# A change to a kernel

A Trainium2 kernel in raw Bass. Each change is traced through the code before it is run; then its result is given, and at the end why.

## The inputs

From the reference program:

~~~python
kernel_name = 'mk_conv_preact_d2_conv_nchw8_r2_1a1ac5'
~~~

The reference program's inputs, by name, type and shape:

~~~text
x: float32 [2, 8, 256, 512]
L0_conv_Wq: float32 [8, 256, 256]
L0_conv_bq: float32 [8, 256]
L0_conv_q_conv_w: float32 [8, 8, 1, 7]
L0_conv_q_conv_b: float32 [8]
L0_conv_Wk: float32 [8, 256, 256]
L0_conv_bk: float32 [8, 256]
L0_conv_k_conv_w: float32 [8, 8, 1, 7]
L0_conv_k_conv_b: float32 [8]
L0_conv_Wv: float32 [8, 256, 256]
L0_conv_bv: float32 [8, 256]
L0_conv_v_conv_w: float32 [8, 8, 1, 7]
L0_conv_v_conv_b: float32 [8]
L0_conv_Wo: float32 [8, 256, 256]
L0_conv_bo: float32 [8, 256]
L0_conv_o_conv_w: float32 [8, 8, 1, 1]
L0_conv_o_conv_b: float32 [8]
L1_conv_weight: float32 [8, 8, 3, 3]
L1_conv_bias: float32 [8]
~~~

## The kernel

This version passes the check below. Parts that the changes do not touch are left out, as marked.

~~~python
import math
from contextlib import ExitStack
import numpy as np
import concourse.bass as bass
from concourse import mybir
FP32 = mybir.dt.float32
BF16 = mybir.dt.bfloat16
ALU = mybir.AluOpType
ACT = mybir.ActivationFunctionType
AX = mybir.AxisListType
B, C, F, W = 2, 8, 256, 512
P = 128
HEADS = 8
DH = F // HEADS
GROUPS = 4
CPG = C // GROUPS
FH = F // P
QKV = 3 * F
TAPS = 7
PAD = TAPS // 2
KW = P // (C // 2)
OW = KW - TAPS + 1
# ... lines 23 to 26 left out
OR = KR - 3
BLOCKS = -(-F // OR)
def sphere_taps():
    polar = np.linspace(1.0 / (2 * F), 1.0 - 1.0 / (2 * F), F) * np.pi
    sin_p, cos_p = np.sin(polar), np.cos(polar)
    scale = np.pi / F
# ... lines 33 to 88 left out
CHUNK = 32
# ... lines 90 to 102 left out
def constants():
    cos, sin = rope_tables()
    part = np.arange(P)
# ... lines 106 to 122 left out
    def sem(name):
        return ctx.enter_context(nc.semaphore(name))
    return sb, ps, sem
def used(n):
    return not isinstance(n, int) or n > 0
QK_ROWS = 3 * DH
# ... lines 129 to 141 stand in the diff
        GT = CPG * FH
        XT = C * FH
        HALVES, QUAD = 2, C // 2
        CHUNKS_X = W // P
        XW = P + 2 * PAD
        TOTAL = B * WINDOWS
        GROUPS_X = B * CHUNKS_X
        PART = QKV // 2
        OC = C * OW
        VR = OC // 2
        xs = [q0_space[:].bitcast(FP32)[:, s * GT * W:(s + 1) * GT * W].rearrange("p (t w) -> p t w", t=GT) for s in range(2)]
        raw = [k0_space[:].bitcast(FP32)[:, s * XT * XW:(s + 1) * XT * XW].rearrange("p (t w) -> p t w", t=XT) for s in range(2)]
        xhl = [sb(f"f_xhl{s}", [P, 2, XT, XW], BF16) for s in range(2)]
        xh, xl = ([t[:, part] for t in xhl] for part in range(2))
        spare = [t.bitcast(FP32)[:, 0:GT * W].rearrange("p (t w) -> p t w", t=GT)
                 for t in (k0_space[:, 2 * XT * XW:], xhl[1][:].rearrange("p a t w -> p (a t w)"))]
# ... lines 158 to 165 stand in the diff
        turned = sb("f_turned", [P, 2, 2 * C, OW])
        vout = [sb(f"f_vout{s}", [VR, 2, F]) for s in range(2)]
        bias = [sb(f"f_bias{half}", [P, QKV]) for half in range(HALVES)]
        edge = sb("f_edge", [P, 2])
        band = sb("f_band", [P, HALVES, 3, OC])
        band_h = sb("f_band_h", [P, HALVES, 3, OC], BF16)
# ... lines 172 to 174 left out
        qk_bias = sb("f_qk_bias", [P, 3, 2 * C])
        qk_bias_parts = sb("f_qk_bias_parts", [P, 3, 2 * C], BF16)
        bias_rows = sb("f_bias_rows", [P, 2, C, OW], BF16)
# ... lines 178 to 185 left out
        shift = sb("f_shift", [P, B * GROUPS])
        rstd = sb("f_rstd", [P, B * GROUPS])
        ones = sb("f_ones", [P, P])
        acc = [ps(f"f_acc{half}", [P, 2, 512]) for half in range(HALVES)]
        acc_qk = ps("f_acc_qk", [P, 2, 512])
        acc_v = ps("f_acc_v", [P, 2, F])
        sums = ps("f_sums", [P, B, 2, GROUPS])
        x_in = [sem(f"f_x_in{s}") for s in range(4)]
        raw_in = [sem(f"f_raw_in{s}") for s in range(2)]
        w_in = [sem(f"f_w_in{s}") for s in range(4)]
        const_in = sem("f_const_in")
        edge_in = sem("f_edge_in")
        band_in = sem("f_band_in")
        bias_in = sem("f_bias_in")
        ones_set = sem("f_ones_set")
        padded = sem("f_padded")
        tile_stats = sem("f_tile_stats")
        group_stats = sem("f_group_stats")
        stat_sums = sem("f_stat_sums")
        moments = sem("f_moments")
# ... lines 206 to 212 stand in the diff
        bias_placed = sem("f_bias_placed")
        xn_done = sem("f_xn_done")
        xh_done = sem("f_xh_done")
        xl_done = sem("f_xl_done")
# ... lines 217 to 221 left out
        yh_done = sem("f_yh_done")
        yl_done = sem("f_yl_done")
# ... lines 224 to 230 left out
        ql_done = sem("f_ql_done")
        q_stored = [sem(f"f_q_stored{s}") for s in range(2)]
        NCONST = 3
# ... lines 234 to 239 stand in the diff
            return n // WINDOWS, n % WINDOWS, n // PER
        def chunk_columns(k):
            return (PAD, 0, XW - PAD) if k == 0 else (0, P * k - PAD, min(XW, W - P * k + PAD))
        def first(j):
            return min(j % PER * OW, P - OW)
# ... lines 245 to 248 left out
        KINDS = (None, 1, 0)
# ... lines 250 to 255 left out
        def valid(g):
            to, frm, cols = chunk_columns(g % CHUNKS_X)
            return slice(to, to + cols)
        def stat_space(k):
            return (xs + spare)[k] if k < GROUPS else xs[k % 2]
        def stat_landed(k):
            return (x_in[k], 16) if k < GROUPS else (x_in[k % 2], 16 * (k // 2))
        def stores_of_v(m, s):
            return sum(2 * QUAD if repeated(k % WINDOWS) else 2 for k in range(s, m, 2))
        def norm_slot(n):
# ... lines 266 to 286 stand in the diff
                sp.wait_ge(v_kept, m + 1)
                for mh in range(2):
                    if skip:
                        for c in range(QUAD):
                            sp.dma_start(V[b, mh * QUAD + c, column(j) + skip:column(j) + OW],
                                         vout[m % 2][c * OW + skip:(c + 1) * OW, mh, :]).then_inc(v_stored[m % 2], 16)
                    else:
                        sp.dma_start(V[b, mh * QUAD:(mh + 1) * QUAD, column(j):column(j) + OW], vout[m % 2][:, mh, :]).then_inc(v_stored[m % 2], 16)
            def store_q(g):
                b, k = g // CHUNKS_X, g % CHUNKS_X
                sp.wait_ge(qh_done, PER * (g + 1))
                sp.wait_ge(ql_done, PER * (g + 1))
                for part in range(2):
                    for a in range(2):
                        for kf in range(FH):
# ... lines 302 to 310 stand in the diff
                for c in range(QUAD):
                    sp.dma_start(bias[half][c * KW:(c + 1) * KW], T["b_qkv"][half * QUAD + c:half * QUAD + c + 1].broadcast_to([KW, QKV])).then_inc(bias_in, 16)
            sp.dma_start(qk_bias[:, 0, :], T["qkv_conv_b"][0:2].rearrange("(a n) c -> a (n c)", a=1).broadcast_to([P, 2 * C])).then_inc(bias_in, 16)
# ... lines 314 to 334 stand in the diff
                    store_v(n - 2)
                if n >= 3 and (n - 2) % PER == PER - 1:
                    store_q((n - 2) // PER)
                if n == Q_FROM:
# ... lines 339 to 350 stand in the diff
                sp.wait_ge(q_stored[s], 16 * STORES * GROUPS_X // 2)
        @block.tensor
        def _(pe):
            def group_sums(b):
                pe.wait_ge(group_stats, GROUPS * (b + 1))
                at = slice(b * GROUPS, (b + 1) * GROUPS)
# ... lines 357 to 361 left out
            def projection(n, half):
                b, j, g = place(n)
                if n % PER == 0:
# ... lines 365 to 372 stand in the diff
                for part in range(2):
                    cols = slice(part * PART, (part + 1) * PART)
                    for f in range(FH):
                        for t, (xx, ww) in enumerate(((xh, wh), (xh, wl), (xl, wh))):
                            for c in range(QUAD):
                                last = nc.tensor.matmul(acc[half][c * KW:(c + 1) * KW, part, 0:PART],
# ... lines 379 to 381 left out
            def convolution(i):
                s, tiled = i % 2, i < len(KINDS)
                if i == 0:
                    pe.wait_ge(bias_placed, 4)
                    pe.wait_ge(band_lo, 2)
                pe.wait_ge(yl_done, 2 * (i + 1))
                if tiled and i:
                    pe.wait_ge(tiled_qk, i)
                if not tiled:
                    pe.wait_ge(preset_qk, i - len(KINDS) + 1)
                for a in range(2):
                    for kf in range(FH):
                        out = acc_qk[:, a, kf * OC:(kf + 1) * OC]
                        loose = not (tiled and kf == 0)
                        feat = slice((a * FH + kf) * P, (a * FH + kf + 1) * P)
                        if tiled:
                            nc.tensor.matmul(out, ones16[:], bias_rows[:, a].rearrange("p c w -> p (c w)"), start=kf == 0, stop=False, skip_group_check=kf == 1)
                        for half in range(HALVES):
                            nc.tensor.matmul(out, yh[half][s][:, feat], band_h[:, half, a, :], start=False, stop=False, skip_group_check=loose)
                            nc.tensor.matmul(out, yh[half][s][:, feat], band_l[:, half, a, :], start=False, stop=False, skip_group_check=loose)
                            last = nc.tensor.matmul(out, yl[half][s][:, feat], band_h[:, half, a, :], start=False, stop=half == 1, skip_group_check=loose)
                last.then_inc(qk_full, 1)
                if tiled and i:
                    pe.wait_ge(tiled_v, 2 * i)
                if not tiled:
                    pe.wait_ge(preset_v, i - len(KINDS) + 1)
                for mh in range(2):
                    loose = not (tiled and mh == 0)
                    rows = slice(mh * VR, (mh + 1) * VR)
                    for half in range(HALVES):
                        nc.tensor.matmul(acc_v[0:VR, mh, :], band_h[:, half, 2, rows], yh[half][s][:, 2 * F:], start=tiled and mh == half == 0, stop=False, skip_group_check=loose)
                        nc.tensor.matmul(acc_v[0:VR, mh, :], band_h[:, half, 2, rows], yl[half][s][:, 2 * F:], start=False, stop=False, skip_group_check=loose)
                        last = nc.tensor.matmul(acc_v[0:VR, mh, :], band_l[:, half, 2, rows], yh[half][s][:, 2 * F:], start=False, stop=half == 1, skip_group_check=loose)
                last.then_inc(v_full, 1)
# ... lines 416 to 426 stand in the diff
                    group_spread(1)
                if n:
                    convolution(turn(n - 1))
            convolution(turn(TOTAL - 1))
        @block.vector
        def _(v):
            def tile_stat(k, t):
                if t == 0:
                    v.wait_ge(*stat_landed(k))
                nc.vector.bn_stats(stats[:, k, 6 * t:6 * t + 6], stat_space(k)[:, t, :]).then_inc(tile_stats, 1)
            def aggregate(b):
                v.wait_ge(tile_stats, GROUPS * GT * (b + 1))
                for k in range(b * GROUPS, (b + 1) * GROUPS):
                    nc.vector.bn_aggr(mv[:, k, :], stats[:, k, :]).then_inc(group_stats, 1)
            def spread(b):
                at = slice(b * GROUPS, (b + 1) * GROUPS)
                v.wait_ge(stat_sums, 2 * b + 1)
                v.wait_ge(group_stats, GROUPS * (b + 1))
                nc.vector.tensor_copy(small[:, b, 0, :], sums[:, b, 0, :]).then_inc(moments, 1)
                nc.vector.tensor_tensor(small[:, b, 1, :], mv[:, at, 0], sums[:, b, 0, :], ALU.subtract).then_inc(moments, 1)
                v.wait_ge(moments, 7 * b + 2)
                nc.vector.tensor_tensor(small[:, b, 2, :], small[:, b, 1, :], small[:, b, 1, :], ALU.mult).then_inc(moments, 1)
# ... lines 449 to 451 left out
            def scales(b):
# ... lines 453 to 456 left out
                nc.vector.tensor_tensor(small[:, b, 5, :], small[:, b, 0, :], rstd[:, at], ALU.mult).then_inc(moments, 1)
                v.wait_ge(moments, 7 * b + 6)
                nc.vector.tensor_scalar(shift[:, at], small[:, b, 5, :], -1.0, None, ALU.mult).then_inc(moments, 1)
            def x_low(g, k):
                v.wait_ge(xh_done, GROUPS * g + k + 1)
                at, cols = slice(k * GT, (k + 1) * GT), valid(g)
# ... lines 463 to 482 stand in the diff
                v.wait_ge(qk_full, turn(m) + 1)
                if m == 0:
                    v.wait_ge(const_in, 16 * NCONST)
                if m >= 2:
                    v.wait_ge(ql_done, m - 1)
                nc.vector.tensor_tensor(straight[m % 2][:], acc_qk[:, :, 0:2 * OC].rearrange("p a (m w) -> p a m w", w=OW),
                                        cos[:, at].unsqueeze(1).unsqueeze(1).broadcast_to([P, 2, 2 * C, OW]), ALU.mult).then_inc(qk_read, 1)
                if m:
                    v.wait_ge(roped, m)
                for e in range(2):
                    nc.vector.tensor_tensor(turned[:, :, (1 - e) * C:(2 - e) * C, :],
                                            acc_qk[:, :, e * OC:(e + 1) * OC].rearrange("p a (m w) -> p a m w", w=OW),
                                            sin[e][:, at].unsqueeze(1).unsqueeze(1).broadcast_to([P, 2, C, OW]), ALU.mult).then_inc(qk_read, 1)
            for k in range(GROUPS):
                for t in range(GT):
                    tile_stat(k, t)
            aggregate(0)
# ... lines 500 to 532 stand in the diff
                        y_low(n, half)
                if n:
                    rope_products(n - 1)
                if STAT_FIRST <= n < STAT_AGGR:
# ... lines 537 to 544 left out
                if n == STAT_AGGR + 5:
                    scales(1)
                if n < TOTAL and norm_slot(n):
                    x_low(*norm_slot(n))
        @block.scalar
# ... lines 550 to 556 stand in the diff
            def x_high(g, k):
                b, s, kg = g // CHUNKS_X, g % 2, g // CHUNKS_X * GROUPS + k
# ... lines 559 to 564 stand in the diff
                nc.scalar.activation(raw[s][:, at, cols], raw[s][:, at, cols], ACT.Identity, bias=shift[:, kg:kg + 1],
                                     scale=rstd[:, kg:kg + 1]).then_inc(xn_done, 1)
                act.wait_ge(xn_done, GROUPS * g + k + 1)
                nc.scalar.activation(xh[s][:, at, cols], raw[s][:, at, cols], ACT.Copy).then_inc(xh_done, 1)
            def y_high(n, half):
# ... lines 570 to 583 stand in the diff
                if e is None:
                    nc.scalar.activation(inner_qk[:], acc_qk[:, :, 0:2 * OC].rearrange("p a (m w) -> p a m w", w=OW)[:, :, :, PAD], ACT.Copy).then_inc(tiled_qk, 1)
                else:
                    nc.scalar.activation(edge_qk[e][:], acc_qk[:, :, 0:2 * OC], ACT.Copy).then_inc(tiled_qk, 1)
            def tile_v(i):
                e = KINDS[i]
                act.wait_ge(v_full, i + 1)
                for mh in range(2):
                    nc.scalar.activation(all_v[2 if e is None else e][:, mh, :], acc_v[0:VR, mh, :], ACT.Identity, bias=v_bias[:, mh:mh + 1]).then_inc(tiled_v, 1)
            def place_qk(n):
# ... lines 594 to 596 left out
                else:
                    act.wait_ge(tiled_qk, len(KINDS))
                to = acc_qk[:, :, 0:2 * OC]
                if e is None:
                    nc.scalar.activation(to.rearrange("p a (m w) -> p a m w", w=OW), inner_qk[:].unsqueeze(3).broadcast_to([P, 2, 2 * C, OW]),
                                         ACT.Copy).then_inc(preset_qk, 1)
                else:
                    nc.scalar.activation(to, edge_qk[e][:], ACT.Copy).then_inc(preset_qk, 1)
            def place_v(n):
# ... lines 606 to 608 left out
                else:
                    act.wait_ge(tiled_v, 2 * len(KINDS))
                nc.scalar.activation(acc_v[0:VR], all_v[2 if e is None else e][:], ACT.Copy).then_inc(preset_v, 1)
            def q_high(m):
# ... lines 613 to 616 left out
                at = slice(first(j) + repeated(j), first(j) + OW)
                nc.scalar.activation(qout[g % 2][0][:, :, :, at], straight[m % 2][:, :, :, repeated(j):], ACT.Copy).then_inc(qh_done, 1)
            def keep_v(m):
                act.wait_ge(v_full, turn(m) + 1)
# ... lines 621 to 650 stand in the diff
                    deviation(1)
                if n < TOTAL and norm_slot(n):
                    x_high(*norm_slot(n))
                if 1 <= n <= TOTAL:
# ... lines 655 to 659 left out
        def _(pool):
            def clear_pad(g):
                if g >= 2:
                    pool.wait_ge(acc_full, 2 * PER * (g - 1))
                if g == CHUNKS_X - 1:
                    pool.wait_ge(tile_stats, GT * GROUPS)
                at = slice(0, PAD) if g % CHUNKS_X == 0 else slice(XW - PAD, XW)
                nc.gpsimd.memset(xhl[g % 2][:, :, :, at], 0.0).then_inc(padded, 1)
            def q_low(m):
# ... lines 669 to 671 left out
                nc.gpsimd.tensor_tensor(qout[g % 2][1][:, :, :, at], straight[m % 2][:, :, :, repeated(j):], qout[g % 2][0][:, :, :, at],
                                        ALU.subtract).then_inc(ql_done, 1)
            def rope_sum(m):
                pool.wait_ge(qk_read, 3 * (m + 1))
                nc.gpsimd.tensor_tensor(straight[m % 2][:].rearrange("p a m w -> p (a m w)"), straight[m % 2][:].rearrange("p a m w -> p (a m w)"),
                                        turned[:].rearrange("p a m w -> p (a m w)"), ALU.add).then_inc(roped, 1)
            nc.gpsimd.memset(ones[:], 1.0 / P).then_inc(ones_set, 1)
# ... lines 679 to 687 stand in the diff
                if 1 <= n <= TOTAL:
                    rope_sum(n - 1)
                g = n // PER + 1
                if n % PER == 1 and g < GROUPS_X and g % CHUNKS_X in (0, CHUNKS_X - 1):
                    clear_pad(g)
def attend(nc, T, QK, V, Z, mixing, q0, k0, qk0_in):
    with ExitStack() as ctx:
        sb, ps, sem = allocators(nc, ctx)
        wmix, bmix, group, slot, side, centre, w_side, w_centre = mixing
        QT = W // P
        STEPS = HEADS * QT
        UNITS = B * C
        PAIR = B * CHANNELS
        QUAD = P // DH
# ... lines 702 to 739 left out
        qk_in = [qk0_in, [sem(f"a_qk_in1{part}") for part in range(2)]]
# ... lines 741 to 760 left out
        z_stored = [sem(f"a_z_stored{s}") for s in range(FH)]
# ... lines 762 to 770 left out
        def dve_lows(n, g):
            return DVE_LOWS * n + QUAD * (g + 1) // EVERY
        def pool_lows(n, g):
            return STEPS * n + QUAD * (g + 1) - dve_lows(n, g)
        SPLIT = STEPS
        TURN = SPLIT + 3
# ... lines 777 to 784 stand in the diff
            for t, f in ops:
                at[t].append(f)
            for slot in at:
# ... lines 788 to 793 left out
        def sets(first, emit):
            return [(STEPS * n + first + QUAD * g, lambda n=n, g=g: emit(n, g)) for n in range(UNITS) for g in range(SETS)]
        def quads(first, emit):
            return [(STEPS * n + first + QUAD * QT * m, lambda n=n, m=m: emit(n, m)) for n in range(UNITS) for m in range(SETS // QT)]
        def units(first, emit):
            return [(STEPS * n + first, lambda n=n: emit(n)) for n in range(UNITS)]
# ... lines 800 to 807 stand in the diff
            sp.dma_start(ident[:], T["ident"]).then_inc(const_in, 16)
            def load_qk(i, s, part):
                if i:
                    sp.wait_ge(col_full, STEPS * (PAIR * (i - 1) + CHANNELS * (s + 1)) - (1 - part) * QT * HALF)
                load_rows(sp, QK, q[s], 0, i, s, part, qk_in[s][part])
# ... lines 813 to 817 left out
            def load_wo(i, m):
                if i:
                    sp.wait_ge(out_kept, FH * (PAIR * (i - 1) + CHANNELS * (B - 1) + m + 1))
                sp.dma_start(wo[m][:], T["w_o"][CHANNELS * i + m].rearrange("(h p) f -> p h f", p=P)).then_inc(wo_in[m], 16)
                sp.dma_start(bo[m][:], T["b_o"][CHANNELS * i + m]).then_inc(wo_in[m], 16)
# ... lines 823 to 838 left out
            for r in range(KR):
                sp.dma_start(wmix[r * C:(r + 1) * C, r * C:(r + 1) * C], T["w_mix"]).then_inc(mixing_in, 16)
            sp.dma_start(bmix[:], T["b_mix"].rearrange("(a c) n -> a c n", a=1).broadcast_to([KR, C, 1])).then_inc(mixing_in, 16)
            sp.dma_start(group[:], T["same_group"]).then_inc(mixing_in, 16)
            sp.dma_start(slot[:], T["slot"]).then_inc(mixing_in, 16)
            for kx in range(3):
                for ky in range(3):
                    to = w_centre if kx == 1 else w_side
                    p0 = (ky if kx == 1 else kx // 2 * 3 + ky) * KR
                    for p1 in (p0, p0 + P // 2) if kx == 1 else (p0,):
                        sp.dma_start(to[p1:p1 + KR], T["w_sphere"][kx, ky:ky + 1].broadcast_to([KR, C, C])).then_inc(mixing_in, 16)
            sp.dma_start(side[:], T["side"]).then_inc(mixing_in, 16)
            sp.dma_start(centre[:], T["centre"]).then_inc(mixing_in, 16)
# ... lines 852 to 855 left out
        def _(pe):
            def row_scores(n, t):
                step, s, m = STEPS * n + t, entry(n), n % CHANNELS
                h, qt = t // QT, t % QT
                if m == 0 and t % (QT * HALF) == 0:
                    pe.wait_ge(qk_in[s][h // HALF], 16 * QK_LOADS * (n // PAIR + 1))
# ... lines 862 to 865 left out
            def turn_max(n):
# ... lines 867 to 869 left out
                if n >= 2:
                    pe.wait_ge(out_kept, FH * (n - 1))
# ... lines 872 to 907 left out
            def tail(n, j, part):
                at = slice(part * PART, (part + 1) * PART)
                if part == 0:
                    if j == 0:
                        pe.wait_ge(divided, SETS // QT * (n + 1))
                        pe.wait_ge(max_kept, min(n + 2, UNITS))
                        pe.wait_ge(wo_in[n % CHANNELS], 32 * (n // PAIR + 1))
                    else:
# ... lines 916 to 922 stand in the diff
        def _(ve):
            ve.wait_ge(const_in, 16)
            nc.vector.tensor_copy(ident16[:], ident[:]).then_inc(ident16_set, 1)
# ... lines 926 to 930 left out
            def split_max(n):
                ve.wait_ge(max_done, STEPS * (n + 1))
                nc.vector.tensor_tensor(negmax[n % PAIR][:, 1, :].rearrange("p (h t) -> p h t", t=QT), negmax[n % PAIR][:, 0, :].rearrange("p (h t) -> p h t", t=QT),
                                        maxhigh[n % PAIR][:, 0:HEADS, :], ALU.subtract).then_inc(max_split, 1)
            def low_part(n, t):
# ... lines 936 to 938 left out
                nc.vector.tensor_tensor(pl[p][:, r, :], prob[p][:, r, :], ph[p][:, r, :], ALU.subtract).then_inc(lo_dve, 1)
            def divide(n, m):
                quad = SETS // QT * n + m
                if m == 0 and n >= 2:
                    ve.wait_ge(out_full, FH * (n - 1))
                ve.wait_ge(mixed, QT * (quad + 1))
                ve.wait_ge(inverted, quad + 1)
                nc.vector.tensor_tensor(oT[n % 2][:, m, :], mix[:], inverse[quad % 2][:], ALU.mult).then_inc(divided, 1)
            pipeline(steps(0, row_max) + units(SPLIT, split_max) + lows(EXP + 1, low_part, False) + quads(KEEP, divide))
        @block.scalar
        def _(act):
            act.preload_act_table_set("natural_log_exp_and_others")
            def v_high(n):
# ... lines 952 to 954 left out
                nc.scalar.activation(vh[n % 2][:], v[n % 2][:], ACT.Copy).then_inc(v_hi, 1)
            def keep_max(n):
                act.wait_ge(max_turned, n + 1)
                nc.scalar.activation(maxrows[n % PAIR][:], turned, ACT.Copy).then_inc(max_kept, 1)
# ... lines 959 to 961 left out
            def exp(n, t):
# ... lines 963 to 967 left out
                nc.scalar.activation(prob[sets_done % RING][:, t % QUAD, :], col[step % 2][:], ACT.Exp).then_inc(exp_done, 1)
            def log_weight(n, m):
                quad = SETS // QT * n + m
                act.wait_ge(mixed, QT * (quad + 1))
                nc.scalar.activation(logs[quad % 2][:], weight[:], ACT.Ln).then_inc(logged, 1)
            def invert(n, m):
# ... lines 974 to 977 left out
                nc.scalar.activation(inverse[quad % 2][:], logs[quad % 2][:], ACT.Exp, scale=-1.0).then_inc(inverted, 1)
            def keep_out(n, j):
                act.wait_ge(out_full, FH * n + j + 1)
                if n:
                    act.wait_ge(z_stored[j], 16 * n)
                nc.scalar.activation(z[j][:], out[:], ACT.Identity, bias=bo[n % CHANNELS][:, j:j + 1]).then_inc(out_kept, 1)
            def store_z(n, j):
                act.wait_ge(out_kept, FH * n + j + 1)
# ... lines 986 to 988 left out
            for j in range(FH):
                act.wait_ge(z_stored[j], 16 * UNITS)
        @block.gpsimd
        def _(pool):
# ... lines 993 to 1001 left out
            def v_low(n):
                pool.wait_ge(v_hi, n + 1)
                nc.gpsimd.tensor_tensor(vl[n % 2][:], v[n % 2][:], vh[n % 2][:], ALU.subtract).then_inc(v_lo, 1)
            def low_part(n, t):
# ... lines 1006 to 1008 left out
                nc.gpsimd.tensor_tensor(pl[p][:, r, :], prob[p][:, r, :], ph[p][:, r, :], ALU.subtract).then_inc(lo_pool, 1)
            pipeline(units(EXP - 1, v_low) + lows(EXP + 1, low_part, True))
def blend(nc, T, Z, X1, XP, out, mixing, spaces):
    with ExitStack() as ctx:
        sb, ps, sem = allocators(nc, ctx)
# ... lines 1014 to 1016 left out
        U, RAWS, RES, TWO, ACCS = 3, 3, 3, 2, 3
        M = OR * C
# ... lines 1019 to 1021 left out
        WSPAN = W + max(max(blk[3]) - min(blk[3]) for blk in SPHERE_WINDOWS)
# ... lines 1023 to 1039 left out
        bias = sb("b_bias", [M, 1])
        raw = [sb(f"b_raw{s}", [P, WSPAN]) for s in range(RAWS)]
# ... lines 1042 to 1054 left out
        x_in = [sem(f"b_x_in{s}") for s in range(U)]
        bias_in = sem("b_bias_in")
# ... lines 1057 to 1073 left out
        raw_in = [sem(f"b_raw_in{s}") for s in range(RAWS)]
# ... lines 1075 to 1077 left out
        xl_done = sem("b_xl_done")
# ... lines 1079 to 1105 left out
        def landed(q):
# ... lines 1107 to 1130 left out
        def _(sp):
            def load_pair(g):
# ... lines 1133 to 1138 left out
                for t in range(2):
                    sp.dma_start(x[s][:, t, :], T["x"][b, :, (2 * n + t) * KR:(2 * n + t + 1) * KR].rearrange("c h w -> h c w")).then_inc(x_in[s], 16)
            def load_raw(q):
# ... lines 1142 to 1144 left out
                r0, c0, cols = source
# ... lines 1146 to 1151 left out
                sp.dma_start(raw[s][:, 0:cols], X1[b, r0:r0 + KR, :, c0:c0 + cols].rearrange("h c w -> (h c) w")).then_inc(raw_in[s], 16)
# ... lines 1153 to 1190 left out
        def _(pe):
# ... lines 1192 to 1199 left out
            def make(k):
# ... lines 1201 to 1206 left out
                cols = slice(chunk * (CHUNK * OR), (chunk + 1) * (CHUNK * OR))
# ... lines 1208 to 1219 left out
            def window(q):
# ... lines 1221 to 1224 left out
                to = acc_s[q % 2][0:M, :]
                for t, products in enumerate(entries):
                    s = (step + t) % TWO
                    pe.wait_ge(xl_done, step + t + 1)
                    for j, (e, at) in enumerate(products):
                        first, end = t == j == 0, t == len(entries) - 1 and j == len(products) - 1
# ... lines 1231 to 1362 left out
        def _(act):
# ... lines 1364 to 1384 left out
            def normalise(q, t):
# ... lines 1386 to 1389 left out
                if source:
                    cols = source[2]
                    frm = raw[index % RAWS][:, 0:cols]
                    act.wait_ge(raw_in[index % RAWS], 16 * (index // RAWS + 1))
                else:
                    cols = W + 1
                    frm = polar[tiles[t]]
# ... lines 1397 to 1445 left out
def program(nc, T, out):
    def dram(name, shape, dt=FP32):
        return nc.dram_tensor(name, shape, dt).ap()
    QK = dram("QK", (B, 2, 2, FH, P, C // 2, W // P, 2, P), BF16)
# ... lines 1450 to 1453 left out
    with ExitStack() as ctx:
        sb, _, sem = allocators(nc, ctx)
        each = HEADS * (W // P) * CHANNELS * P
        spaces = [sb("q0", [P, each], BF16), sb("k0", [P, 2 * 2 * C * FH * (P + 2 * PAD)], BF16)]
        q0, k0 = (t[0:SHIFTED, 0:each].rearrange("r (h t o w) -> r h t o w", h=HEADS, t=W // P, o=CHANNELS) for t in spaces)
        qk0_in = [sem(f"qk0_in{part}") for part in range(2)]
# ... lines 1460 to 1471 left out
def kernel(**inputs):
# ... lines 1473 to 1497 left out
    T, ins = {}, {}
    for name, v in arrays.items():
        v = np.ascontiguousarray(v)
        ins["in_" + name] = v
        T[name] = nc.dram_tensor("in_" + name, v.shape, mybir.dt.from_np(v.dtype), kind="ExternalInput").ap()
# ... lines 1503 to 1505 left out
~~~

## The check

Each version is built for the chip and then run in the instruction-level simulator with its race detector on. The run must end, and the outputs must be finite and agree with the reference within bounds. A version can fail by a data race, a semaphore race, a deadlock, NaN or inf, wrong values, a read of memory that it has not written, or a refusal by the build. The simulator fills memory that was never written with NaN and refuses most reads of bytes that still belong to an earlier tile. The race detector takes semaphore waits and drains, with what follows from them, as order. Queue order serves between TensorE's matmuls and transposes, except in the row-tile case below; on another engine it does not order a compute instruction's write after an earlier compute instruction's read, whatever the distance. It also counts as data races, when nothing orders them, two engines on one PSUM bank and 32-partition quadrant, reads included; two matmuls from different row tiles of one tiling mode into one bank and quadrant; and two Pool instructions in which different Q7 cores both read or both write the same 16 partitions, the cores being counted from each operand's start partition. A wait on an engine's compute instruction covers its earlier compute instructions. Most reads of SBUF or PSUM bytes last written under another tensor's name are refused, padding included.

## Change 1, to the kernel above

~~~diff
--- before.py
+++ after.py
@@ -129,13 +129,16 @@
 SHIFTED = QK_ROWS + 2
 CHANNELS = 2
 HALF = HEADS // 2
+def load_row_part(sp, QK, tile, a, i, s, part, landed, r, f):
+    heads = slice(part * HALF, (part + 1) * HALF)
+    which = ((0, 0, 1), (0, 1, 0))[a][r]
+    rows = slice(r * DH + f * (DH // FH), r * DH + (f + 1) * (DH // FH))
+    src = QK[s, which, a, f, :, i].rearrange("(h d) t o w -> d h (t o w)", h=HEADS)
+    sp.dma_start(tile[rows, heads].rearrange("d h t o w -> d h (t o w)"), src[:, heads]).then_inc(landed, 16)
 def load_rows(sp, QK, tile, a, i, s, part, landed):
-    heads = slice(part * HALF, (part + 1) * HALF)
-    for r, which in enumerate(((0, 0, 1), (0, 1, 0))[a]):
+    for r in range(3):
         for f in range(FH):
-            rows = slice(r * DH + f * (DH // FH), r * DH + (f + 1) * (DH // FH))
-            src = QK[s, which, a, f, :, i].rearrange("(h d) t o w -> d h (t o w)", h=HEADS)
-            sp.dma_start(tile[rows, heads].rearrange("d h t o w -> d h (t o w)"), src[:, heads]).then_inc(landed, 16)
+            load_row_part(sp, QK, tile, a, i, s, part, landed, r, f)
 def front(nc, T, QK, V, q0_space, k0_space, q0, k0, qk0_in):
     with ExitStack() as ctx:
         sb, ps, sem = allocators(nc, ctx)
@@ -158,8 +161,9 @@
         wh = [sb(f"f_wh{c}", [P, FH, QKV], BF16) for c in range(C)]
         wl = [sb(f"f_wl{c}", [P, FH, QKV], BF16) for c in range(C)]
         qout = [[sb(f"f_qout{s}{part}", [P, 2, 2 * C, P], BF16) for part in ("h", "l")] for s in range(2)]
-        w = [qout[c // 2][c % 2][:].rearrange("p a m w -> p (a m w)").bitcast(FP32)[:, 0:FH * QKV].rearrange("p (f n) -> p f n", f=FH)
-             for c in range(4)]
+        homes = [qout[c // 2][c % 2][:].rearrange("p a m w -> p (a m w)") for c in range(4)] \
+            + [k0_space[:, 2 * XT * XW:], q0_space[:], q0_space[:, 2 * GT * W:], xhl[1][:].rearrange("p a t w -> p (a t w)")]
+        w = [t.bitcast(FP32)[:, 0:FH * QKV].rearrange("p (f n) -> p f n", f=FH) for t in homes]
         yh = [[sb(f"f_yh{half}{s}", [P, QKV], BF16) for s in range(2)] for half in range(HALVES)]
         yl = [[sb(f"f_yl{half}{s}", [P, QKV], BF16) for s in range(2)] for half in range(HALVES)]
         straight = [sb(f"f_straight{s}", [P, 2, 2 * C, OW]) for s in range(2)]
@@ -206,7 +210,7 @@
         std_ready = sem("f_std_ready")
         norm_ready = sem("f_norm_ready")
         w_hi = sem("f_w_hi")
-        w_lo = [sem(f"f_w_lo{s}") for s in range(2)]
+        w_lo = sem("f_w_lo")
         band_hi = sem("f_band_hi")
         band_lo = sem("f_band_lo")
         bias_split = sem("f_bias_split")
@@ -234,6 +238,7 @@
         SCALE = 1.0 / math.sqrt(F)
         STORES = 2 * 2 * 2
         Q_FROM, K_FROM = WINDOWS + 2 * PER + 1, 2 * WINDOWS - PER + 1
+        PIECES = 4
         STAT_FIRST, STAT_EACH = 1, 2
         STAT_AGGR = STAT_FIRST + GROUPS * GT // STAT_EACH
         def place(n):
@@ -266,21 +271,27 @@
             b, j, g = place(n)
             return (g + 1, n % PER) if g + 1 < GROUPS_X and n % PER < GROUPS else None
         block = ctx.enter_context(nc.Block())
+        def load_chunk(queue, g):
+            b, k, s = g // CHUNKS_X, g % CHUNKS_X, g % 2
+            to, frm, cols = chunk_columns(k)
+            if g == 1:
+                queue.wait_ge(w_lo, QUAD + 1)
+            if g >= 2:
+                queue.wait_ge(xl_done, GROUPS * (g - 1))
+            queue.dma_start(raw[s][:, :, to:to + cols], T["x"][b, :, :, frm:frm + cols].rearrange("c (f p) w -> p (c f) w", p=P)).then_inc(raw_in[s], 16)
+        def load_w(queue, c):
+            if c >= QUAD:
+                queue.wait_ge(tile_stats, GT * (3, 1, 2, 4)[c - QUAD])
+            queue.dma_start(w[c], T["w_qkv"][c].rearrange("(h p) n -> p h n", p=P)).then_inc(w_in[c % 4], 16)
         @block.sync
         def _(sp):
             def load_stats(k):
                 b, g = k // GROUPS, k % GROUPS
-                if k >= GROUPS:
-                    sp.wait_ge(tile_stats, GT * (k - 1 if k >= GROUPS + 2 else k - GROUPS + 1))
+                if k >= GROUPS + 2:
+                    sp.wait_ge(tile_stats, GT * (k - 1))
+                elif k >= GROUPS:
+                    sp.wait_ge(w_lo, k + 2)
                 sp.dma_start(stat_space(k), T["x"][b, g * CPG:(g + 1) * CPG].rearrange("c (f p) w -> p (c f) w", p=P)).then_inc(stat_landed(k)[0], 16)
-            def load_chunk(g):
-                b, k, s = g // CHUNKS_X, g % CHUNKS_X, g % 2
-                to, frm, cols = chunk_columns(k)
-                if g == 1:
-                    sp.wait_ge(tile_stats, GT * (GROUPS - 1))
-                if g >= 2:
-                    sp.wait_ge(xl_done, GROUPS * (g - 1))
-                sp.dma_start(raw[s][:, :, to:to + cols], T["x"][b, :, :, frm:frm + cols].rearrange("c (f p) w -> p (c f) w", p=P)).then_inc(raw_in[s], 16)
             def store_v(m):
                 b, j, g = place(m)
                 skip, rows = repeated(j), OW - repeated(j)
@@ -302,9 +313,11 @@
                             sp.dma_start(QK[b, part, a, kf, :, :, k].rearrange("p c o w -> p c (o w)"),
                                          qout[g % 2][part][:, a, kf * C:(kf + 1) * C, :].rearrange("p (c o) w -> p c (o w)", o=2)
                                          ).then_inc(q_stored[g % 2], 16)
+            def load_piece(a, tile, e):
+                r, part, f = e // 2 % 3, e // 6, e % 2
+                load_row_part(sp, QK, tile, a, 0, 0, part, qk0_in[part], r, f)
             for k in range(GROUPS):
                 load_stats(k)
-            load_chunk(0)
             sp.dma_start(band[:], T["band"]).then_inc(band_in, 16)
             sp.dma_start(edge[:], T["edge"]).then_inc(edge_in, 16)
             for half in range(HALVES):
@@ -314,21 +327,20 @@
             for mh in range(2):
                 sp.dma_start(v_bias[:, mh:mh + 1], T["qkv_conv_b"][2, mh * QUAD:(mh + 1) * QUAD].rearrange("(o w a) -> o w a", w=1, a=1)
                              .broadcast_to([QUAD, OW, 1])).then_inc(bias_in, 16)
+            for c in range(QUAD, C):
+                load_w(sp, c)
             sp.dma_start(cos[:], T["cos"]).then_inc(const_in, 16)
             for s in range(2):
                 sp.dma_start(sin[s][:], T["sin"][s]).then_inc(const_in, 16)
-            for c in range(4, C):
-                sp.wait_ge(w_lo[c % 2], (c - 4) // 2 + 1)
-                sp.dma_start(w[c % 4], T["w_qkv"][c].rearrange("(h p) n -> p h n", p=P)).then_inc(w_in[c % 4], 16)
-            load_chunk(1)
+            load_chunk(sp, 1)
             for k in range(GROUPS, GROUPS + 2):
                 load_stats(k)
             for n in range(TOTAL + 2):
                 g = n // PER + 3
                 if n % PER == PER - 1 and g < GROUPS_X:
-                    load_chunk(g)
+                    load_chunk(sp, g)
                 if n == 0:
-                    load_chunk(2)
+                    load_chunk(sp, 2)
                 if n in (STAT_FIRST + 2, STAT_FIRST + 4):
                     load_stats(GROUPS + 2 + (n - STAT_FIRST - 2) // 2)
                 if 2 <= n:
@@ -339,12 +351,12 @@
                     for t in range(2):
                         sp.wait_ge(q_stored[t], 16 * STORES * CHUNKS_X // 2)
                     sp.wait_ge(tile_stats, B * GROUPS * GT)
-                    for part in range(2):
-                        load_rows(sp, QK, q0, 0, 0, 0, part, qk0_in[part])
                 if n == K_FROM:
                     sp.wait_ge(xl_done, GROUPS * GROUPS_X)
-                    for part in range(2):
-                        load_rows(sp, QK, k0, 1, 0, 0, part, qk0_in[part])
+                for a, tile, start in ((0, q0, Q_FROM), (1, k0, K_FROM)):
+                    if start <= n < start + PIECES:
+                        for r in range(3 * (n - start), 3 * (n - start + 1)):
+                            load_piece(a, tile, r)
             for s in range(2):
                 sp.wait_ge(v_stored[s], 16 * stores_of_v(TOTAL, s))
             for s in range(2):
@@ -365,8 +377,7 @@
                     pe.wait_ge(xl_done, GROUPS * (g + 1))
                     pe.wait_ge(padded, pads(g))
                 if n == 0:
-                    for s in range(2):
-                        pe.wait_ge(w_lo[s], QUAD // 2 * (half + 1))
+                    pe.wait_ge(w_lo, QUAD * (half + 1))
                 if n:
                     pe.wait_ge(yl_done, 2 * turn(n - 1) + half + 1)
                 at = slice(first(j), first(j) + KW)
@@ -416,11 +427,14 @@
             pe.wait_ge(ones_set, 2)
             group_sums(0)
             group_spread(0)
-            for i in range(len(KINDS)):
-                convolution(i)
+            convolution(0)
             for n in range(TOTAL):
                 projection(n, 0)
+                if n == 0:
+                    convolution(1)
                 projection(n, 1)
+                if n == 0:
+                    convolution(2)
                 if n == STAT_AGGR + 1:
                     group_sums(1)
                 if n == STAT_AGGR + 3:
@@ -463,20 +477,21 @@
                 nc.vector.tensor_tensor(xl[g % 2][:, at, cols], raw[g % 2][:, at, cols], xh[g % 2][:, at, cols], ALU.subtract).then_inc(xl_done, 1)
             def w_low(c):
                 v.wait_ge(w_hi, c + 1)
-                nc.vector.tensor_tensor(wl[c][:], w[c % 4], wh[c][:], ALU.subtract).then_inc(w_lo[1], 1)
+                nc.vector.tensor_tensor(wl[c][:], w[c], wh[c][:], ALU.subtract).then_inc(w_lo, 1)
             def y_low(n, half):
                 s = turn(n) % 2
                 v.wait_ge(yh_done, 2 * turn(n) + half + 1)
                 nc.vector.tensor_tensor(yl[half][s][:].rearrange("p (a n) -> p a n", a=2), acc[half][:, :, 0:PART],
                                         yh[half][s][:].rearrange("p (a n) -> p a n", a=2), ALU.subtract).then_inc(yl_done, 1)
-            def bias_low(i, half):
+            def bias_low(i):
                 e = KINDS[i]
-                v.wait_ge(yh_done, 2 * i + half + 1)
-                if e is None:
-                    nc.vector.tensor_tensor(yl[half][i % 2][:], bias[half][:], yh[half][i % 2][:], ALU.subtract).then_inc(yl_done, 1)
-                else:
-                    nc.vector.scalar_tensor_tensor(yl[half][i % 2][:], bias[half][:], edge[:, e:e + 1], yh[half][i % 2][:],
-                                                   ALU.mult, ALU.subtract).then_inc(yl_done, 1)
+                for half in range(HALVES):
+                    v.wait_ge(yh_done, 2 * i + half + 1)
+                    if e is None:
+                        nc.vector.tensor_tensor(yl[half][i % 2][:], bias[half][:], yh[half][i % 2][:], ALU.subtract).then_inc(yl_done, 1)
+                    else:
+                        nc.vector.scalar_tensor_tensor(yl[half][i % 2][:], bias[half][:], edge[:, e:e + 1], yh[half][i % 2][:],
+                                                       ALU.mult, ALU.subtract).then_inc(yl_done, 1)
             def rope_products(m):
                 b, j, g = place(m)
                 at = slice(column(j), column(j) + OW)
@@ -500,33 +515,19 @@
             spread(0)
             variance(0)
             scales(0)
-            for k in range(GROUPS):
-                x_low(0, k)
-            for c in range(1, QUAD, 2):
-                w_low(c)
+            x_low(0, 0)
             v.wait_ge(band_hi, 2)
             nc.vector.scalar_tensor_tensor(band_l[:, :, 0:1], band[:, :, 0:1], SCALE, band_h[:, :, 0:1],
                                            ALU.mult, ALU.subtract).then_inc(band_lo, 1)
             nc.vector.tensor_tensor(band_l[:, :, 1:3], band[:, :, 1:3], band_h[:, :, 1:3], ALU.subtract).then_inc(band_lo, 1)
-            v.wait_ge(bias_in, 16 * (C + 3))
-            nc.vector.memset(bias_rows[:], 0.0).then_inc(bias_placed, 1)
-            nc.vector.tensor_scalar(qk_bias[:, 0, 0:C], qk_bias[:, 0, 0:C], SCALE, None, ALU.mult).then_inc(bias_split, 1)
-            v.wait_ge(bias_split, 1)
-            for r in range(3):
-                nc.vector.tensor_copy(qk_bias_parts[:, r, :], qk_bias[:, r, :]).then_inc(bias_split, 1)
-                v.wait_ge(bias_split, 2 * r + 2)
-                if r < 2:
-                    nc.vector.tensor_tensor(qk_bias[:, r + 1, :], qk_bias[:, r, :], qk_bias_parts[:, r, :], ALU.subtract).then_inc(bias_split, 1)
-                    v.wait_ge(bias_split, 2 * r + 3)
-            v.wait_ge(bias_placed, 1)
-            for r in range(3):
-                nc.vector.tensor_copy(bias_rows[32 * r:32 * r + 1].rearrange("p a c w -> p (a c) w"),
-                                      qk_bias_parts[32 * r:32 * r + 1, r, :].unsqueeze(2).broadcast_to([1, 2 * C, OW])).then_inc(bias_placed, 1)
-            for i in range(len(KINDS)):
-                for half in range(HALVES):
-                    bias_low(i, half)
-                if i % 2 == 0:
-                    w_low(QUAD + 1 + i)
+            x_low(0, 1)
+            bias_low(0)
+            x_low(0, 2)
+            x_low(0, 3)
+            for c in range(C):
+                if c in (QUAD, QUAD + 2):
+                    bias_low(c // 2 - 1)
+                w_low(c)
             for n in range(TOTAL + 1):
                 for half in range(HALVES):
                     if n < TOTAL:
@@ -550,7 +551,7 @@
         def _(act):
             def w_high(c):
                 act.wait_ge(w_in[c % 4], 16 * (c // 4 + 1))
-                nc.scalar.activation(wh[c][:], w[c % 4], ACT.Copy).then_inc(w_hi, 1)
+                nc.scalar.activation(wh[c][:], w[c], ACT.Copy).then_inc(w_hi, 1)
             def deviation(b):
                 act.wait_ge(moments, 7 * b + 4)
                 nc.scalar.activation(small[:, b, 4, :], small[:, b, 3, :], ACT.Sqrt).then_inc(std_ready, 1)
@@ -559,6 +560,8 @@
                 if k == 0:
                     act.wait_ge(raw_in[s], 16 * (g // 2 + 1))
                     act.wait_ge(moments, 7 * (b + 1))
+                    if g == 1:
+                        act.wait_ge(w_lo, C)
                     if g >= 2:
                         act.wait_ge(acc_full, 2 * PER * (g - 1))
                 at, cols = slice(k * GT, (k + 1) * GT), valid(g)
@@ -570,14 +573,15 @@
                 act.wait_ge(acc_full, 2 * n + half + 1)
                 act.wait_ge(v_full, turn(n) - 1)
                 nc.scalar.activation(yh[half][turn(n) % 2][:].rearrange("p (a n) -> p a n", a=2), acc[half][:, :, 0:PART], ACT.Copy).then_inc(yh_done, 1)
-            def bias_high(i, half):
+            def bias_high(i):
                 e = KINDS[i]
                 if i >= 2:
                     act.wait_ge(v_full, i - 1)
-                if e is None:
-                    nc.scalar.activation(yh[half][i % 2][:], bias[half][:], ACT.Copy).then_inc(yh_done, 1)
-                else:
-                    nc.scalar.activation(yh[half][i % 2][:], bias[half][:], ACT.Identity, scale=edge[:, e:e + 1]).then_inc(yh_done, 1)
+                for half in range(HALVES):
+                    if e is None:
+                        nc.scalar.activation(yh[half][i % 2][:], bias[half][:], ACT.Copy).then_inc(yh_done, 1)
+                    else:
+                        nc.scalar.activation(yh[half][i % 2][:], bias[half][:], ACT.Identity, scale=edge[:, e:e + 1]).then_inc(yh_done, 1)
             def tile_qk(i):
                 e = KINDS[i]
                 act.wait_ge(qk_full, i + 1)
@@ -621,30 +625,42 @@
                 if m >= 2:
                     act.wait_ge(v_stored[m % 2], 16 * stores_of_v(m, m % 2))
                 nc.scalar.activation(vout[m % 2][:], acc_v[0:VR], ACT.Copy).then_inc(v_kept, 1)
+            act.preload_act_table_set("sqrt_and_others")
+            act.wait_ge(x_in[1], 16)
+            load_chunk(act, 0)
             act.wait_ge(x_in[2], 16)
-            for c in range(4):
-                act.dma_start(w[c], T["w_qkv"][c].rearrange("(h p) n -> p h n", p=P)).then_inc(w_in[c], 16)
+            for c in range(QUAD):
+                load_w(act, c)
             act.wait_ge(band_in, 16)
             nc.scalar.activation(band_h[:, :, 0:1], band[:, :, 0:1], ACT.Copy, scale=SCALE).then_inc(band_hi, 1)
             nc.scalar.activation(band_h[:, :, 1:3], band[:, :, 1:3], ACT.Copy).then_inc(band_hi, 1)
             deviation(0)
-            for k in range(GROUPS):
-                x_high(0, k)
+            x_high(0, 0)
+            x_high(0, 1)
+            act.wait_ge(bias_in, 16 * (C + 3))
+            act.wait_ge(edge_in, 16)
+            bias_high(0)
+            x_high(0, 2)
+            x_high(0, 3)
             for c in range(QUAD):
                 w_high(c)
-            act.wait_ge(bias_in, 16 * (C + 3))
-            act.wait_ge(edge_in, 16)
-            for i in range(len(KINDS)):
-                for half in range(HALVES):
-                    bias_high(i, half)
-                w_high(QUAD + i)
-                tile_qk(i)
-                tile_v(i)
-            w_high(C - 1)
+            bias_high(1)
+            w_high(QUAD)
+            tile_qk(0)
+            tile_v(0)
+            w_high(QUAD + 1)
+            bias_high(2)
+            w_high(QUAD + 2)
+            w_high(QUAD + 3)
+            tile_qk(1)
+            tile_v(1)
             for n in range(TOTAL + 2):
                 for half in range(HALVES):
                     if n < TOTAL:
                         y_high(n, half)
+                if n == 0:
+                    tile_qk(2)
+                    tile_v(2)
                 if n >= 2:
                     q_high(n - 2)
                 if n == STAT_AGGR + 4:
@@ -679,9 +695,20 @@
             pool.wait_ge(ones_set, 1)
             nc.gpsimd.memset(ones16[:], 1.0).then_inc(ones_set, 1)
             clear_pad(0)
-            for c in range(0, C, 2):
-                pool.wait_ge(w_hi, c + 1)
-                nc.gpsimd.tensor_tensor(wl[c][:], w[c % 4], wh[c][:], ALU.subtract).then_inc(w_lo[0], 1)
+            pool.wait_ge(bias_in, 16 * (C + 3))
+            nc.gpsimd.memset(bias_rows[:], 0.0).then_inc(bias_placed, 1)
+            nc.gpsimd.tensor_scalar(qk_bias[:, 0, 0:C], qk_bias[:, 0, 0:C], SCALE, None, ALU.mult).then_inc(bias_split, 1)
+            pool.wait_ge(bias_split, 1)
+            for r in range(3):
+                nc.gpsimd.tensor_copy(qk_bias_parts[:, r, :], qk_bias[:, r, :]).then_inc(bias_split, 1)
+                pool.wait_ge(bias_split, 2 * r + 2)
+                if r < 2:
+                    nc.gpsimd.tensor_tensor(qk_bias[:, r + 1, :], qk_bias[:, r, :], qk_bias_parts[:, r, :], ALU.subtract).then_inc(bias_split, 1)
+                    pool.wait_ge(bias_split, 2 * r + 3)
+            pool.wait_ge(bias_placed, 1)
+            for r in range(3):
+                nc.gpsimd.tensor_copy(bias_rows[32 * r:32 * r + 1].rearrange("p a c w -> p (a c) w"),
+                                      qk_bias_parts[32 * r:32 * r + 1, r, :].unsqueeze(2).broadcast_to([1, 2 * C, OW])).then_inc(bias_placed, 1)
             for n in range(TOTAL + 2):
                 if n >= 2:
                     q_low(n - 2)
@@ -777,8 +804,9 @@
         EXP = TURN + 7
         MIX = EXP + 3 * QUAD
         KEEP = MIX + QUAD * (QT - 1) + 1
-        TAIL = KEEP + QUAD * QT + 2
-        PART = W // 4
+        TAIL = KEEP + QUAD * QT + 3
+        PARTS = 2
+        PART = W // PARTS
         assert TURN + STEPS < TAIL and TAIL + 2 * (QT + 1) < TURN + 2 * STEPS
         def pipeline(ops):
             at = [[] for _ in range(UNITS * STEPS + TAIL)]
@@ -800,8 +828,8 @@
         def tails(first, emit):
             return [(STEPS * n + first + (QT + 1) * j, lambda n=n, j=j: emit(n, j)) for n in range(UNITS) for j in range(FH)]
         def tail_parts(first, emit):
-            return [(STEPS * n + first + (QT + 1) * j + part, lambda n=n, j=j, part=part: emit(n, j, part))
-                    for n in range(UNITS) for j in range(FH) for part in range(QT)]
+            return [(STEPS * n + first + (QT + 1) * j + QT // PARTS * part, lambda n=n, j=j, part=part: emit(n, j, part))
+                    for n in range(UNITS) for j in range(FH) for part in range(PARTS)]
         block = ctx.enter_context(nc.Block())
         @block.sync
         def _(sp):
@@ -916,7 +944,7 @@
                         pe.wait_ge(out_kept, FH * n + j)
                 for f in range(FH):
                     last = nc.tensor.matmul(out[:, at], wo[n % CHANNELS][:, f, j * P:(j + 1) * P], oT[n % 2][:, f, at], start=f == 0, stop=f == FH - 1)
-                if part == QT - 1:
+                if part == PARTS - 1:
                     last.then_inc(out_full, 1)
             pipeline(units(TURN, turn_max) + steps(EXP, col_scores) + steps(0, row_scores) + sets(MIX, mix_set) + tail_parts(TAIL, tail))
         @block.vector
~~~

### Trace

1. The hunks in order.
 - `load_rows` is split into `load_row_part` with the same r, f and heads.
 - `w` grows from four views (the `qout` tensors) to eight, adding k0, q0, q0 and xhl[1].
 - `w_lo` becomes one semaphore. `w_in` stays at four.
 - `PIECES = 4` is added. `load_chunk` and `load_w` now take a queue, and `load_stats` waits on `w_lo` for k = 4, 5.
 - On SP, chunk 0 leaves the queue, w[4..7] load earlier, and the q0/k0 loads are cut into pieces.
 - On PE, the three tiled convolutions are interleaved with projection(0).
 - On DVE, all `w_low` calls and `bias_low(i)` are reordered, and the bias-row work leaves.
 - On ACT, chunk 0, w[0..3], `bias_high`, `w_high` and `tile_*` are reordered.
 - On Pool, the bias-row work arrives and the `wl` work leaves.
 - In attend, `PARTS = 2`, `PART = 256`, and TAIL moves by one.

2. Row loading. `load_piece` uses `r = e // 2 % 3, part = e // 6, f = e % 2`. For e = 0 this gives (r0, part 0, f0), for e = 5 (r2, part 0, f1), and for e = 11 (r2, part 1, f1). That is twelve pieces, six per part, as in `load_rows`. OW = 26, so a 128-column chunk takes 5 windows, which makes PER 5, WINDOWS 20 and TOTAL 40. Q_FROM is 31 and K_FROM is 36. Pieces run at n = 31..34 and 36..39, inside `range(TOTAL + 2)`, and the waits are met at the first n. Closed.

3. Homes of `w`, in bf16 elements per partition. One w is 2·1536 = 3072.
 - w[4] is k0 from 2·16·134 = 4288 to 7360, which is raw[1] and spare[0] (statistic k = 2).
 - w[5] is q0 0..3072, which is xs[0].
 - w[6] is q0 4096..7168, which is xs[1]; q0 holds 8192.
 - w[7] is xhl[1] 0..3072 of 4288, which is spare[1].
 
 `load_w` waits for `GT * (3, 1, 2, 4)` = 12, 4, 8, 16, which covers the statistics of k = 2, 0, 1, 3. The old data is therefore read before each overwrite. Closed.

4. Later writers of those homes. Chunk 1 writes raw[1] after `w_lo` 5, so w[4] is consumed. ACT's read is also covered, because `w_low(c)` waits `w_hi, c + 1`. Statistics k = 4 and 5 write xs[0] and xs[1] after `w_lo` 6 and 7. `x_high(1, 0)` writes xhl[1] after `act.wait_ge(w_lo, C)`. `q_high(0)` writes qout after the projections, which need `w_lo` 4 and 8. All close.

5. Does each w arrival have its own count? The reader is `act.wait_ge(w_in[c % 4], 16 * (c // 4 + 1))`, and the writer is `.then_inc(w_in[c % 4], 16)`. So w[0] waits w_in[0] >= 16 and w[4] waits w_in[0] >= 32. Before the change, w[4] was issued only after `sp.wait_ge(w_lo[c % 2], (c - 4) // 2 + 1)`. That followed `w_hi` 1, and so followed the wait for w[0] itself. The semaphore therefore stood at 16 before the second load began.

6. The same after the change. ACT issues w[0] after `act.wait_ge(x_in[2], 16)` and goes on. SP issues w[4] after `tile_stats` 12. Those counts come from DVE, which waited only for x_in[0..2]. Does any signal from w[0]'s completion reach SP first? SP's earlier instructions are the statistic, band, edge and bias loads, which depend on nothing from ACT. DVE's `tile_stat` depends on `x_in` only. No path is found.

7. Following it on: both loads can be in flight, each adding 16 to w_in[0], from different queues. `w_high(0)`'s wait for 16 can be met by w[4]'s 16, or by a mixture, while w[0] has not fully landed. The Trainium skill's DMA page warns of exactly this for two DMAs in flight sharing one semaphore. It also says that nothing orders DMAs across engines. The pairs 1/5, 2/6 and 3/7 are alike: SP's waits 4, 8 and 16 concern statistics only. `w_high(0)` comes late, after `deviation(0)` and four `x_high` calls, so w[0] will probably have landed by then. But lateness is no order: ACT's intervening waits are on `band_in`, moments, raw_in, bias_in and edge_in, none of which follows w[0]'s landing. This is a semaphore race, with an unordered read of w[0] behind it.

8. Pool's bias work. All operands are in SBUF. `bias_split` runs 1, then 2, 3, 4, 5, 6, and the waits 1, 2, 3, 4, 5, 6 match. The copies to partitions 0, 32 and 64 start at another Q7 core than the full memset, but `pool.wait_ge(bias_placed, 1)` orders them, and the wait for 6 orders the reads. PE's `bias_placed` 4 is one memset plus three copies. Closed.

9. Deadlock search over the prologue.
 - Conv(0) needs `yl_done` 2, which is `bias_low(0)` after `bias_high(0)`.
 - Projection(0,0) needs `xl_done` 4 and `w_lo` 4.
 - ACT runs `bias_high(1)`, then `w_high(4)`, then `tile_qk(0)`, which conv(0) meets.
 - `bias_high(2)` needs `v_full` 1, which conv(0) gives.
 - Conv(1) needs `yl_done` 4 and tiled_qk 1. DVE gives `bias_low(1)` at c = 4.
 - Projection(0,1) needs `w_lo` 8. ACT issues `w_high(7)` before `tile_qk(1)`, so there is no cycle.
 - Conv(2) needs `yl_done` 6, given at c = 6.
 - `tile_qk(2)` comes after `y_high(0, 1)`, and PE does conv(2) after projection(0,1).
 
 No cycle is seen.

10. Attend. STEPS = 32, TURN = 35, EXP = 42, MIX = 54, KEEP = 67, TAIL = 86. The assert holds: 67 < 86 and 96 < 99. Parts fall at 86, 88, 91 and 93. The last part signals through `PARTS - 1`, and each matmul writes 256 of the 512 columns. Closed.

11. Weighing. Buffer reuse, counts and the prologue order close. The fault is `w_in`: its four semaphores are each shared by an ACT load and an SP load that nothing orders any longer. The missing order holds on every schedule, whichever load lands first, and an order checker meets it at `w_high(0)` or at the competing increments. A data-race report on w[0] is the second possibility, since the same wait carries that order. The forecast is a semaphore race.

Verdict before the run: it fails with a semaphore race (chance of passing: 8 in 100).

### Result

The version failed with a semaphore race.

~~~text
SemaphoreRace: Activation (I-6643) waits for semaphore $108 f_w_in0 >= 16, which can be met by Activation (I-6615) (incremented it to 16) and also by SP (I-70) (incremented it to 32): on hardware the wait may pass after either.
~~~

## Trying a fix

Steps 5 to 7 already found this fault: `f_w_in0` is `w_in[0]`, Activation's wait for 16 is the one in `w_high(0)`, Activation's increment is w[0]'s, and SP's is w[4]'s. A repair must order each SP load behind its partner's landing; the shared `load_w` mends all four pairs.

~~~diff
--- before.py
+++ after.py
@@ -283,4 +283,5 @@
             if c >= QUAD:
                 queue.wait_ge(tile_stats, GT * (3, 1, 2, 4)[c - QUAD])
+                queue.wait_ge(w_in[c - QUAD], 16)
             queue.dma_start(w[c], T["w_qkv"][c].rearrange("(h p) n -> p h n", p=P)).then_inc(w_in[c % 4], 16)
         @block.sync
~~~

SP's second increment now follows the 16 that `w_high(0)` counts, so it cannot stand in for w[0]; pairs 1/5, 2/6 and 3/7 close alike. No semaphore or space is added. The new risk is deadlock: ACT issues w[0..3] after `x_in[1]` and `x_in[2]`, which SP's first loads supply, so no cycle forms. The remaining doubt is a second fault in the reordered prologue or in attend's tail that the first one hid. Chance of passing: 87 in 100.

The patched version passed the check.

The run confirms that ordering each SP load behind its partner clears the race; the patched version was not run on a chip. The cause's "must order each SP load behind its partner's landing" is too strong: eight semaphores in the `w_in` list, with `load_w` and `w_high` indexing them by c and each wait in `w_high` for 16, need no such order. The patch cures the fault but over-orders, giving up the overlap of w[c] with w[c + 4].

## Why change 1 failed

A wait for at least a count is safe from an increment ordered after it, or after the increments that it counted; w[4]'s increment was neither. Before the change `sp.wait_ge(w_lo[c % 2], (c - 4) // 2 + 1)` gave that order.

The Trainium skill's DMA page gives the chip's side: stale data was observed on trn2 where two DMAs in flight shared one semaphore. So a chip could read w[0] before it has landed; that is likely rare here, because `w_high(0)` comes late (not run).

The trace in hindsight. The forecast was right, and by the right cause: steps 5 to 7 decided it.

Step 8 is false in one detail: the copy to partition 0 starts where the full memset starts, so the same Q7 core serves it; only the copies to partitions 32 and 64 fall to another core, and the wait on `bias_placed` orders them as the step says. Step 7's list of ACT's intervening waits leaves out `xn_done`, which ACT's own `x_high` raises, so its conclusion stands.

Step 2's PER, WINDOWS and TOTAL rest on left-out lines. The patched version's pass settles the open doubts of steps 3, 4, 8 and 9 for the check, with one reserve: its SP loads of w[4..7] also wait for w[0..3] to land.

To carry over. When a change lets a second DMA issue earlier or from another queue, check each wait on a completion semaphore that it shares with another load: an increment that the wait does not count must be ordered after the wait, or after the increments that the wait counts. A removed wait may have been what gave that order.
